# A change to a kernel

A Trainium2 kernel in Tile. Each change is traced through the code before it is run; then its result is given, and at the end why.

## The inputs

From the reference program:

~~~python
kernel_name = 'mk_macaron_d1_jaxref_r8_fc1be9'
def setup_inputs(seed: int=0):
    np.random.seed(seed)
    _w = jnp.asarray
    def _L0_attn_setup():
        import jax, jax.numpy as jnp
        import numpy as np
        import math
        D_MODEL = 128
        N_HEADS = 16
        D_HEAD = D_MODEL // N_HEADS
        BLOCK = 256
        ROPE_BASE = 10000.0
        B, N = (2, 256)
        HEAD_TYPES = np.arange(N_HEADS) % 4
        PI_BITS = (HEAD_TYPES >> 1 & 1).astype(np.float32)
        E_BITS = (HEAD_TYPES & 1).astype(np.float32)
        def _rotate(t, cos, sin):
            t1 = t[..., 0::2]
            t2 = t[..., 1::2]
            r1 = t1 * cos - t2 * sin
            r2 = t1 * sin + t2 * cos
            return jnp.stack([r1, r2], axis=-1).reshape(t.shape)
        key = jax.random.key(seed)
        k1, k2, k3 = jax.random.split(key, 3)
        x = jax.random.normal(k1, (B, N, D_MODEL), dtype=jnp.float32)
        w_qkv = jax.random.normal(k2, (D_MODEL, 3 * D_MODEL), dtype=jnp.float32) * D_MODEL ** (-0.5)
        w_o = jax.random.normal(k3, (D_MODEL, D_MODEL), dtype=jnp.float32) * D_MODEL ** (-0.5)
        log_xi = jnp.full((N_HEADS,), math.log(BLOCK / 8.0), dtype=jnp.float32)
        return {'x': x, 'w_qkv': w_qkv, 'w_o': w_o, 'log_xi': log_xi}
    _L0_attn_in = _L0_attn_setup()
    def _L0_ffn_setup():
        import jax, jax.numpy as jnp
        import numpy as np
        D_MODEL = 128
        D_FF = 512
        NUM_EXPERTS = 8
        TOP_K = 2
        BATCH = 4
        SEQ = 256
        key = jax.random.key(seed)
        ks = jax.random.split(key, 8)
        s = 0.02
        x = jax.random.normal(ks[0], (BATCH, SEQ, D_MODEL), dtype=jnp.float32)
        router_w = jax.random.normal(ks[1], (D_MODEL, NUM_EXPERTS), dtype=jnp.float32) * s
        router_b = jnp.zeros((NUM_EXPERTS,), dtype=jnp.float32)
        W1 = jax.random.normal(ks[2], (NUM_EXPERTS, D_MODEL, D_FF), dtype=jnp.float32) * s
        b1 = jnp.zeros((NUM_EXPERTS, D_FF), dtype=jnp.float32)
        W2 = jax.random.normal(ks[3], (NUM_EXPERTS, D_FF, D_MODEL), dtype=jnp.float32) * s
        b2 = jnp.zeros((NUM_EXPERTS, D_MODEL), dtype=jnp.float32)
        return {'x': x, 'router_w': router_w, 'router_b': router_b, 'W1': W1, 'b1': b1, 'W2': W2, 'b2': b2}
    _L0_ffn_in = _L0_ffn_setup()
    _d = {'L0_attn_x': _L0_attn_in['x'], 'L0_attn_w_qkv': _L0_attn_in['w_qkv'], 'L0_attn_w_o': _L0_attn_in['w_o'], 'L0_attn_log_xi': _L0_attn_in['log_xi'], 'L0_ffn_router_w': _L0_ffn_in['router_w'], 'L0_ffn_router_b': _L0_ffn_in['router_b'], 'L0_ffn_W1': _L0_ffn_in['W1'], 'L0_ffn_b1': _L0_ffn_in['b1'], 'L0_ffn_W2': _L0_ffn_in['W2'], 'L0_ffn_b2': _L0_ffn_in['b2']}
    _x0 = _d['L0_attn_x']
    _d['L0_attn_x'] = jax.random.normal(jax.random.fold_in(jax.random.key(seed), 1), (8, 512, 128), dtype=_x0.dtype)
    del _x0
    return _d
~~~

## The kernel

This version passes the check below. Parts that the changes do not touch are left out, as marked.

~~~python
from collections import deque
from contextlib import ExitStack, contextmanager
from functools import partial
import concourse.bass as bass
import concourse.tile as tile
from concourse import mybir
from concourse.bass import ts
from concourse.masks import make_causal_mask, make_identity, make_lower_triangular
from concourse._compat import with_exitstack
FP = mybir.dt.float32
BF = mybir.dt.bfloat16
I32 = mybir.dt.int32
AF = mybir.ActivationFunctionType
ALU = mybir.AluOpType
AX = mybir.AxisListType
PSUM = bass.MemoryType.PSUM
SP = mybir.EngineType.SP
P = 128
B, N, D = 8, 512, 128
T = N // P
H, DH = 16, 8
G = H // 4
SLOT = 32
E, FF = 8, 512
C = FF // P
LN_EPS = 1e-5
MASKED = -1e30
COL_POS = 8
COL_MAX = 9
SUM_LIMIT = 2.0**60
W_LIMIT = 1e15
LARGEST = 3.4e38
ROOMS = [(2, 384), (3, 512), (3, 512)]
CAP = max(cap for _, cap in ROOMS)
CT = CAP // P
STOP = object()
def common_constants(nc, const, aps, names):
    w = {}
    rw_sb = const.tile([P, E], FP, name=f"rw_{names}")
    nc.scalar.dma_start(rw_sb, aps["router_w"])
    rb_sb = const.tile([P, E], FP, name=f"rb_{names}")
    nc.scalar.dma_start(rb_sb, aps["router_b"].partition_broadcast(P))
    b1_sb = const.tile([E * C, P], FP, name=f"b1_{names}")
    nc.scalar.dma_start(b1_sb, aps["b1"].rearrange("e (c p) -> (e c) p", p=P))
    b2_sb = const.tile([E, D], FP, name=f"b2_{names}")
    nc.scalar.dma_start(b2_sb, aps["b2"])
    w1_sb = const.tile([P, E, FF], FP, name=f"w1_{names}")
    w2_sb = const.tile([P, E, C, D], FP, name=f"w2_{names}")
# ... lines 49 to 51 left out
    wqkv_sb = const.tile([P, 3 * D], FP, name=f"wqkv_{names}")
    nc.scalar.dma_start(wqkv_sb, aps["w_qkv"])
    wo_sb = const.tile([P, D], FP, name=f"wo_{names}")
    nc.scalar.dma_start(wo_sb, aps["w_o"])
    rope_sb = const.tile([P, 2, T, DH], FP, name=f"rope_{names}")
    nc.scalar.dma_start(rope_sb, aps["rope"])
    pos_sb = const.tile([P, T], FP, name=f"pos_{names}")
    nc.scalar.dma_start(pos_sb, aps["pos"])
    xi_sb = const.tile([P, H], FP, name=f"xi_{names}")
    nc.scalar.dma_start(xi_sb, aps["log_xi"].partition_broadcast(P))
    ident = const.tile([P, P], FP, name=f"ident_{names}")
    make_identity(nc, ident)
    sel = const.tile([E, E, P], FP, name=f"sel_{names}")
# ... lines 65 to 69 left out
    before = const.tile([P, E, E], FP, name=f"before_{names}")
# ... lines 71 to 75 left out
    neg_half = const.tile([P, T], FP, name=f"neg_half_{names}")
    nc.gpsimd.memset(neg_half, -0.5)
    nc.scalar.activation(xi_sb, xi_sb, AF.Exp)
    decay = const.tile([P, H], FP, name=f"decay_{names}")
# ... lines 80 to 87 left out
class General:
    def __init__(self, tc, ctx, aps, names, nb):
        self.tc, self.nc, self.names, self.nb = tc, tc.nc, names, nb
        nc = self.nc
        def pool(name, bufs, **kw):
            return ctx.enter_context(tc.tile_pool(name=f"{name}_{names}", bufs=bufs, **kw))
# ... lines 94 to 106 left out
        b1T = const.tile([P, E * C], FP, name=f"b1T_{names}")
        b1_ps = self.ps_t.tile([P, 512], FP, tag="tr", name=f"b1ps_{names}")
# ... lines 109 to 111 left out
        self.causal = const.tile([P, P], FP, name=f"causal_{names}")
        make_causal_mask(nc, self.causal, mask_val=MASKED)
        self.causal_T = const.tile([P, P], FP, name=f"causalT_{names}")
        make_lower_triangular(nc, self.causal_T, val=MASKED, diag=False)
        self.qpads, self.kpads, self.vpads = [], [], []
        for i in range(nb):
            q_ = const.tile([P, T, H, SLOT], FP, name=f"qpad_{i}_{names}")
            k_ = const.tile([P, T, H, SLOT], FP, name=f"kpad_{i}_{names}")
            v_ = const.tile([P, T, H, SLOT], FP, name=f"vpad_{i}_{names}")
# ... lines 121 to 132 left out
    def layernorm_T(self, xt, key):
        nc, small = self.nc, self.small
        stats = small.tile([P, T, 6], FP, tag="stats", name=f"stats_{key}")
        mv = small.tile([P, T, 2], FP, tag="mv", name=f"mv_{key}")
# ... lines 137 to 140 left out
        var = small.tile([P, T], FP, tag="var", name=f"var_{key}")
        nc.vector.tensor_scalar(var, mv[:, :, 1], LN_EPS, None, ALU.add)
        rstd = small.tile([P, T], FP, tag="rstd", name=f"rstd_{key}")
        nc.gpsimd.tensor_tensor(rstd, var, self.neg_half, ALU.pow)
        xn = self.p2.tile([P, T, D], FP, tag="xn", name=f"xn_{key}")
# ... lines 146 to 150 left out
        tp = self.ps_t.tile([P, N], FP, tag="tr", name=f"xnT_ps_{key}")
        for t in range(T):
            nc.tensor.transpose(tp[:, ts(t, P)], xn[:, t, :], self.ident)
        xnT = self.p2.tile([P, N], FP, tag="xnT", name=f"xnT_{key}")
        nc.vector.tensor_copy(xnT, tp)
        return xnT
    def router(self, xnT, key):
        nc, small = self.nc, self.small
        lp = self.ps_t.tile([P, 512], FP, tag="tr", name=f"lg_ps_{key}")
# ... lines 160 to 163 left out
        lg = small.tile([P, T, E], FP, tag="lg", name=f"lg_{key}")
# ... lines 165 to 170 left out
        gt = small.tile([P, T, E, E], FP, tag="gt", name=f"gt_{key}")
        eq = small.tile([P, T, E, E], FP, tag="eq", name=f"eq_{key}")
# ... lines 173 to 178 left out
        rank = small.tile([P, T, E], FP, tag="rank", name=f"rank_{key}")
        nc.vector.tensor_reduce(rank, gt, AX.X, ALU.add)
        top = small.tile([P, T], FP, tag="top", name=f"top_{key}")
        nc.vector.tensor_reduce(top, lg, AX.X, ALU.max)
        ex = small.tile([P, T, E], FP, tag="ex", name=f"ex_{key}")
# ... lines 184 to 188 left out
        tot = small.tile([P, T], FP, tag="tot", name=f"tot_{key}")
        nc.vector.tensor_reduce(tot, ex, AX.X, ALU.add)
        nc.vector.reciprocal(tot, tot)
        gates = small.tile([P, T, E], FP, tag="gates", name=f"gates_{key}")
# ... lines 193 to 195 left out
        gp = self.ps_t.tile([P, N], FP, tag="tr", name=f"gT_ps_{key}")
        for t in range(T):
            nc.tensor.transpose(gp[:E, ts(t, P)], gates[:, t, :], self.ident)
        gT = self.p2.tile([E, N], FP, tag="gT", name=f"gT_{key}")
        nc.vector.tensor_copy(gT, gp[:E, :])
        return gT
    def ffn(self, xt, dst, key):
# ... lines 203 to 205 left out
        bp = self.ps_t.tile([P, N], FP, tag="tr", name=f"b2_ps_{key}")
        nc.tensor.matmul(bp, self.b2_sb, gT, start=True, stop=True)
        acc = self.p2.tile([P, N], FP, tag="acc", name=f"acc_{key}")
        nc.scalar.copy(acc, bp)
        def up(e):
            h = self.p2.tile([P, C, N], FP, tag="h", name=f"h_{key}_{e}")
            for cc in range(C // 2):
                z = self.ps_big.tile([P, 2, N], FP, tag="big", name=f"z_{key}_{e}_{cc}")
# ... lines 214 to 228 left out
        def down(e, h):
            gbp = self.ps_t.tile([P, N], FP, tag="tr", name=f"gb_ps_{key}_{e}")
            nc.tensor.matmul(gbp, self.sel[:, e, :], gT, start=True, stop=True)
            gb = self.p3.tile([P, N], FP, tag="gb", name=f"gb_{key}_{e}")
            nc.scalar.copy(gb, gbp)
            y = self.ps_y.tile([P, N], FP, tag="y", name=f"y_{key}_{e}")
# ... lines 235 to 238 left out
            yg = self.p2.tile([P, N], FP, tag="yg", name=f"yg_{key}_{e}")
# ... lines 240 to 246 left out
        op = self.ps_t.tile([P, T, D], FP, tag="tr", name=f"accT_ps_{key}")
# ... lines 248 to 250 left out
    def qkv_slots(self, xt, key, i):
# ... lines 252 to 254 left out
        qkv = self.p2.tile([P, T, 3 * D], FP, tag="qkv", name=f"qkv_{key}")
        for t in range(T):
            pp = self.ps_t.tile([P, 512], FP, tag="tr", name=f"qkv_ps_{key}_{t}")
# ... lines 258 to 267 left out
        r = [self.p1.tile(shape, FP, tag=f"r{j}", name=f"r{j}_{key}") for j in range(4)]
# ... lines 269 to 280 left out
    def slots_T(self, pad, g, dst_name, tag, copy):
        tp = self.ps_t.tile([P, N], FP, tag="tr", name=f"{dst_name}_ps")
        for t in range(T):
            self.nc.tensor.transpose(
                tp[:, ts(t, P)],
                pad[:, t, 4 * g : 4 * g + 4, :].rearrange("p h s -> p (h s)"),
                self.ident,
            )
        dst = self.p2.tile([P, N], FP, tag=tag, name=dst_name)
        copy(dst, tp)
        return dst
    def scores_shifted(self, key, g, i, o):
# ... lines 293 to 296 left out
        for qt in range(T):
            n = (qt + 1) * P
            for pr in range(2):
                s = self.ps_big.tile([P, 2, N], FP, tag="big", name=f"s_{key}_{g}_{qt}_{pr}")
# ... lines 301 to 316 left out
        for kt in range(T):
            n = N - kt * P
            for pr in range(2):
                st = self.ps_big.tile(
# ... lines 321 to 332 left out
                ee = self.p3.tile([P, 2, N], FP, tag="ee", name=f"ee_{key}_{g}_{kt}_{pr}")
# ... lines 334 to 341 left out
    def attention(self, xt, dst, key, i):
        nc = self.nc
        self.qkv_slots(xt, key, i)
        o_tok = self.p2.tile([P, T, D], FP, tag="o_tok", name=f"o_tok_{key}")
        for g in range(G):
            o = self.ps_o.tile([P, N], FP, tag="o", name=f"o_{key}_{g}")
            self.scores_shifted(key, g, i, o)
            oT = self.p2.tile([P, N], FP, tag="oT", name=f"oT_{key}_{g}")
            nc.scalar.copy(oT, o)
            op = self.ps_t.tile([P, T, 4, SLOT], FP, tag="tr", name=f"otok_ps_{key}_{g}")
# ... lines 352 to 355 left out
            rec = self.small.tile([P, T, 4], FP, tag="rec", name=f"rec_{key}_{g}")
# ... lines 357 to 361 left out
        tp = self.ps_t.tile([P, N], FP, tag="tr", name=f"aT_ps_{key}")
        for t in range(T):
            nc.tensor.transpose(tp[:, ts(t, P)], o_tok[:, t, :], self.ident)
        aT = self.p2.tile([P, N], FP, tag="oT", name=f"aT_{key}")
        nc.scalar.copy(aT, tp)
        pp = self.ps_t.tile([P, T, D], FP, tag="tr", name=f"proj_ps_{key}")
# ... lines 368 to 372 left out
def general_path(tc, aps):
    with ExitStack() as ctx:
        s = General(tc, ctx, aps, "gen", 1)
        nc = tc.nc
        with tc.For_i(0, B, 1) as b:
            xt = s.xp.tile([P, T, D], FP, tag="x", name="x_gen")
            nc.sync.dma_start(xt, aps["x"][bass.ds(b, 1)].rearrange("o (t p) d -> p (o t) d", p=P))
            x1 = s.xo.tile([P, T, D], FP, tag="x1", name="x1_gen")
            s.ffn(xt, x1, "gf")
            x2 = s.xo.tile([P, T, D], FP, tag="x2", name="x2_gen")
            s.attention(x1, x2, "ga", 0)
            x3 = s.xo.tile([P, T, D], FP, tag="x3", name="x3_gen")
# ... lines 385 to 389 left out
    def __init__(self, seqs, cap, key, xs, ys):
        self.seqs, self.cap, self.key, self.xs, self.ys = seqs, cap, key, xs, ys
        self.ct = cap // P
        self.parts = [(t, min(3 if cap > 4 * P else 4, self.ct - t))
                      for t in range(0, self.ct, 3 if cap > 4 * P else 4)]
        self.placed = 0
        self.pieces = E * (len(self.parts) * (1 + C) + self.ct) + 1
class InTurn:
    def __init__(self, main):
        self.main = main
    def __getattr__(self, name):
        op = getattr(self.main.nc.gpsimd, name)
        def call(*args, **kw):
            ins = op(*args, **kw)
            self.main.in_turn(ins.ins)
            if name == "indirect_dma_start":
                self.main.behind_mark(ins.ins)
            return ins
        return call
class Main:
    def __init__(self, tc, ctx, aps):
        self.tc, self.nc, self.aps = tc, tc.nc, aps
        nc = self.nc
        def pool(name, bufs, **kw):
            return ctx.enter_context(tc.tile_pool(name=name, bufs=bufs, **kw))
# ... lines 415 to 423 left out
        self.jobs, self.mark = deque(), None
        self.adds, self.unit = deque(), 0
        const = self.const
        self.x = [const.tile([P, T, D], FP, name=f"x_{b}") for b in range(B)]
        def load(name, shape, src, engine=nc.sync):
            t = const.tile(shape, FP, name=name)
            engine.dma_start(t, src)
            return t
# ... lines 432 to 434 left out
        zeros = self.zeros = const.tile([P, CT, D], FP, name="zeros")
# ... lines 436 to 442 left out
        self.w1_sb = const.tile([P, E, FF], FP, name="w1_sb")
        self.w2_sb = const.tile([P, E, C, D], FP, name="w2_sb")
        self.b2_sb = const.tile([P, E, D], FP, name="b2_sb")
# ... lines 446 to 460 left out
        self.ident = ident = const.tile([P, P], FP, name="ident")
        make_identity(nc, ident)
        self.before = before = const.tile([P, E, E], FP, name="before")
# ... lines 464 to 468 left out
        self.neg_half = const.tile([P, T], FP, name="neg_half")
        nc.gpsimd.memset(self.neg_half, -0.5)
        self.earlier = const.tile([P, P], BF, name="earlier")
# ... lines 472 to 476 left out
        self.keep = const.tile([P, P], FP, name="keep")
# ... lines 478 to 482 left out
        self.ones = const.tile([P, P], BF, name="ones")
        nc.gpsimd.memset(self.ones, 1.0)
        self.ones_f = const.tile([P, 1], FP, name="ones_f")
        nc.gpsimd.memset(self.ones_f, 1.0)
        self.number = const.tile([P, E], FP, name="number")
# ... lines 488 to 491 left out
        self.counts = const.tile([1, 6, E], FP, name="counts")
        self.recs = const.tile([P, B, G, T, 4], FP, name="recs")
        self.ops, self.o_tok, self.normal, self.whole = {}, {}, {}, {}
    @contextmanager
    def banks(self, *pools):
        self.phase += 1
        with ExitStack() as ctx:
            for name, bufs in pools:
                setattr(self, f"ps_{name}", ctx.enter_context(
                    self.tc.tile_pool(name=f"ps_{name}_{self.phase}", bufs=bufs, space=PSUM)
                ))
            yield
    def in_turn(self, ins, scatter=False):
        last, scatters = self.turn
        for before in [last] if scatter else [last, *scatters]:
            if before is not None:
                self.tc.add_manual_dep(
                    ins, before.name,
                    mybir.DependencyInfo(
                        mybir.DependencyClass.NoSync, mybir.DependencyReason.DATA
                    ),
                    reason="order of the program",
                )
        self.turn = (last, [*scatters, ins]) if scatter else (ins, [])
    def behind_mark(self, ins):
        if self.mark is not None:
            self.tc.add_manual_dep(
                ins, self.mark.name,
                mybir.DependencyInfo(mybir.DependencyClass.Sync, mybir.DependencyReason.DATA),
                reason="transfers kept apart",
            )
    def transfer(self, second=False):
        if self.jobs and (
            not second or len(self.jobs) > 4 or any(urgent for urgent, _ in self.jobs)
        ):
            self.jobs.popleft()[1]()
    def additions(self):
        while self.adds and self.adds[0][0] <= self.unit:
            self.adds.popleft()[1]()
    def bank(self, shape, name):
        return self.ps_m.tile(shape, FP, tag="m", name=name)
    def bias_columns(self):
        nc = self.nc
        self.b1T = self.const.tile([P, E * C], FP, name="b1T")
        b1_ps = self.bank([P, 512], "b1_ps")
        nc.tensor.transpose(b1_ps[:, : E * C], self.b1_sb, self.ident[: E * C, : E * C])
        nc.vector.tensor_copy(self.b1T, b1_ps[:, : E * C])
    def load_x(self, *seqs):
        for b in seqs:
            self.nc.sync.dma_start(self.x[b], self.aps["x"][b].rearrange("(t p) d -> p t d", p=P))
    def clear(self, i):
        cap = ROOMS[i][1]
        self.nc.sync.dma_start(
            self.xs[i][: E * cap, :].rearrange("(p e r) d -> p e r d", p=P, e=E),
            self.zeros[:, : cap // P].unsqueeze(1).to_broadcast([P, E, cap // P, D]),
        )
    def slots(self):
        const = self.const
        self.qpad = const.tile([P, T, H, SLOT], FP, name="qpad")
        self.kpad = const.tile([P, T, H, SLOT], FP, name="kpad")
        self.vpads = [const.tile([P, T, H, SLOT], FP, name=f"vpad_{i}") for i in range(2)]
        for t_ in (self.qpad, self.kpad, *self.vpads):
            self.nc.scalar.copy(
                t_.rearrange("p t h s -> p (t h s)"),
                self.zeros[:, 0, 0:1].to_broadcast([P, T * H * SLOT]),
            )
    def attention_constants(self):
        nc, const = self.nc, self.const
        pos_sb, xi_sb = self.pos_sb, self.xi_sb
        nc.scalar.activation(xi_sb, xi_sb, AF.Exp)
        decay = const.tile([P, H], FP, name="decay")
        nc.vector.reciprocal(decay, xi_sb)
        nc.vector.memset(decay.rearrange("p (a two) -> p a two", two=2)[:, :, 0], 0.0)
        ndp = const.tile([P, T, H], FP, name="ndp")
        for t in range(T):
            nc.vector.tensor_scalar(
                ndp[:, t, :], decay, pos_sb[:, t : t + 1], -1.0, ALU.mult, ALU.mult
            )
        for t in range(T):
            self.pool.tensor_copy(self.qpad[:, t, :, COL_POS], decay)
        self.pool.tensor_copy(self.qpad[:, :, :, COL_MAX], ndp)
        nc.vector.tensor_copy(
            self.kpad[:, :, :, COL_POS], pos_sb.unsqueeze(2).to_broadcast([P, T, H])
        )
        self.pool.memset(self.kpad[:, :, :, COL_MAX], 1.0)
        for v_ in self.vpads:
            self.pool.memset(v_[:, :, :, DH], 1.0)
    def layernorm(self, xt, key):
        nc, small = self.nc, self.small
        stats = small.tile([P, T, 6], FP, tag="stats", name=f"stats_{key}")
        mv = small.tile([P, T, 2], FP, tag="mv", bufs=3, name=f"mv_{key}")
# ... lines 583 to 587 left out
        var = small.tile([P, T], FP, tag="var", name=f"var_{key}")
        nc.vector.tensor_scalar(var, mv[:, :, 1], LN_EPS, None, ALU.add)
        rstd = small.tile([P, T], FP, tag="rstd", bufs=3, name=f"rstd_{key}")
        self.pool.tensor_tensor(rstd, var, self.neg_half, ALU.pow)
        yield
        xn = self.p3.tile([P, T, D], FP, tag="xn", name=f"xn_{key}")
        for t in range(T):
# ... lines 595 to 597 left out
            )
        yield
        return xn
    def normalise(self, b):
        self.normal[b] = yield from self.layernorm(self.x[b], f"n{b}")
    def transposed(self, xn, key, copy):
        nc = self.nc
        tp = self.bank([P, N], f"xnT_ps_{key}")
        for t in range(T):
            nc.tensor.transpose(tp[:, ts(t, P)], xn[:, t, :], self.ident)
        xnT = self.p2.tile([P, N], FP, tag="xnT", name=f"xnT_{key}")
        copy(xnT, tp)
        return xnT
    def open_group(self, seqs, cap, i, key):
        const = self.const
        g = Group(seqs, cap, key, self.xs[i], self.ys[i])
        assert len(seqs) <= ROOMS[i][0] and cap <= ROOMS[i][1]
        g.to = const.tile([P, len(g.seqs), T, 2], I32, name=f"to_{key}")
        g.back = const.tile([P, len(g.seqs), T, 2], I32, name=f"back_{key}")
        g.gates = const.tile([P, len(g.seqs), T, 2], FP, name=f"gates_{key}")
        g.seen = const.tile([P, E], BF, name=f"seen_{key}")
        return g
    def route(self, g, i, urgent=False):
# ... lines 621 to 623 left out
        if b in self.normal:
            xn = self.normal.pop(b)
        else:
            xn = yield from self.layernorm(self.x[b], key)
        xnT = self.transposed(xn, key, nc.vector.tensor_copy)
        yield
        lp = self.bank([P, 512], f"lg_ps_{key}")
        for t in range(T):
# ... lines 632 to 634 left out
        lg = small.tile([P, T, E], FP, tag="lg", name=f"lg_{key}")
# ... lines 636 to 641 left out
        gt = small.tile([P, T, E, E], FP, tag="gt", name=f"gt_{key}")
        eq = small.tile([P, T, E, E], FP, tag="eq", name=f"eq_{key}")
# ... lines 644 to 649 left out
        rank = small.tile([P, T, E], FP, tag="rank", name=f"rank_{key}")
        yield
        nc.vector.tensor_reduce(rank, gt, AX.X, ALU.add)
        mask = small.tile([P, T, E], BF, tag="mask", name=f"mask_{key}")
# ... lines 654 to 664 left out
        if i > 0:
            nc.tensor.matmul(
                pos, self.ones, g.seen.unsqueeze(1).to_broadcast([P, T, E]),
                start=False, stop=True,
            )
        posb = small.tile([P, T, E], FP, tag="posb", name=f"posb_{key}")
# ... lines 671 to 674 left out
        sm = small.tile([P, T, 2, E], FP, tag="sm", name=f"sm_{key}")
# ... lines 676 to 680 left out
        nc.vector.tensor_scalar(g.back[:, i], g.to[:, i], E * g.cap - 1, None, ALU.min)
        def scatter(t, r):
            ins = nc.gpsimd.indirect_dma_start(
                out=g.xs[:, :],
                out_offset=bass.IndirectOffsetOnAxis(ap=g.to[:, i, t, r : r + 1], axis=0),
                in_=xn[:, t, :], in_offset=None,
            ).ins
            tc.declare_no_dep(ins, group=f"xs_{g.key}", reason="no row has two tokens")
            tc.add_to_no_dep_group(f"xs_{g.key}", ins)
            self.in_turn(ins, scatter=True)
            self.behind_mark(ins)
            g.placed += 1
        for t in range(T):
            for r in range(2):
                self.jobs.append((urgent, partial(scatter, t, r)))
        with nc.allow_low_precision(reason="counts of at most 32, exact in bf16"):
# ... lines 697 to 699 left out
            else:
                more = small.tile([P, E], BF, tag="more", name=f"more_{key}")
                nc.vector.tensor_reduce(more, by_e, AX.X, ALU.add)
                nc.vector.tensor_tensor(g.seen, g.seen, more, ALU.add)
        yield
        top = small.tile([P, T], FP, tag="top", name=f"top_{key}")
        nc.vector.tensor_reduce(top, lg, AX.X, ALU.max)
        ex = small.tile([P, T, E], FP, tag="ex", name=f"ex_{key}")
# ... lines 708 to 710 left out
        nc.scalar.activation(ex, ex, AF.Exp)
        yield
        nc.vector.scalar_tensor_tensor(ex, rank, 1.0, ex, ALU.is_equal, ALU.mult)
        e2 = small.tile([P, T], FP, tag="e2", name=f"e2_{key}")
        nc.vector.tensor_reduce(e2, ex, AX.X, ALU.max)
        tot = small.tile([P, T], FP, tag="tot", name=f"tot_{key}")
        nc.vector.tensor_scalar(tot, e2, 1.0, 2.0, ALU.add, ALU.mult)
        nc.vector.reciprocal(g.gates[:, i, :, 0], tot)
        nc.vector.tensor_tensor(g.gates[:, i, :, 1], g.gates[:, i, :, 0], e2, ALU.mult)
        yield
    def close_group(self, g, k):
        assert g.placed == 2 * T * len(g.seqs)
        nc = self.nc
        cp = self.bank([P, 512], f"cnt_ps_{g.key}")
        nc.tensor.matmul(cp[:1, :E], self.ones[:, 0:1], g.seen, start=True, stop=True)
        nc.vector.tensor_scalar(self.counts[:, k], cp[:1, :E], -float(g.cap), None, ALU.add)
    def experts(self, g):
        nc = self.nc
        key = g.key
        def fetch(e):
            xb = self.fp.tile([P, CT, D], FP, tag="xb", bufs=4, name=f"xb_{key}_{e}")
            nc.sync.dma_start(
                xb[:, : g.ct], g.xs[: E * g.cap, :].rearrange("(t p e) d -> e p t d", p=P, e=E)[e]
            )
            return xb
        def up(e, xb):
            xT = self.fp.tile([P, CAP], FP, tag="xT", name=f"xT_{key}_{e}")
            h = self.fp.tile([P, C, CAP], FP, tag="h", name=f"h_{key}_{e}")
            def turn(t0, nt):
                n0, n = t0 * P, nt * P
                tp = self.bank([P, N], f"xbT_ps_{key}_{e}_{t0}")
                for t in range(nt):
                    nc.tensor.transpose(tp[:, ts(t, P)], xb[:, t0 + t, :], self.ident)
                if self.evac == "act":
                    nc.scalar.copy(xT[:, n0 : n0 + n], tp[:, :n])
                else:
                    nc.vector.tensor_copy(xT[:, n0 : n0 + n], tp[:, :n])
# ... lines 748 to 765 left out
        def down(e, h):
            ys = self.fp.tile([P, CT, D], FP, tag="ysb", name=f"ysb_{key}_{e}")
# ... lines 768 to 812 left out
    def combine(self, g, i, dst=None, urgent=False, ahead=False):
        nc = self.nc
        b = g.seqs[i]
        x = self.x[b]
        self.whole[b] = False
        def add(t, yts):
            for r in range(2):
                nc.vector.scalar_tensor_tensor(
                    x[:, t, :], yts[r], g.gates[:, i, t, r : r + 1], x[:, t, :],
                    ALU.mult, ALU.add,
                )
            if t == T - 1:
                self.whole[b] = True
                if dst is not None:
                    nc.sync.dma_start(dst[b].rearrange("(t p) d -> p t d", p=P), x)
        yts = {}
        def gather(t, r):
            yt = self.yp.tile([P, D], FP, tag=f"yt{r}", name=f"yt_{g.key}_{b}_{t}_{r}")
            self.pool.indirect_dma_start(
                out=yt[:, :], out_offset=None, in_=g.ys[:, :],
                in_offset=bass.IndirectOffsetOnAxis(
                    ap=g.back[:, i, t, r : r + 1], axis=0
                ),
            )
            yts[t, r] = yt
            if r == 1:
                self.adds.append((self.unit + 2, partial(add, t, [yts[t, 0], yts[t, 1]])))
        new = [(urgent, partial(gather, t, r)) for t in range(T) for r in range(2)]
        if ahead:
            self.jobs.extendleft(reversed(new))
        else:
            self.jobs.extend(new)
        yield
    def project(self, b):
        nc = self.nc
        vpad = self.vpads[b % 2]
        key = f"a{b}"
        assert self.whole[b], b
        xn = yield from self.layernorm(self.x[b], key)
        xnT = self.transposed(xn, key, nc.vector.tensor_copy)
        yield
        qkv = self.p1.tile([P, T, 3 * D], FP, tag="qkv", name=f"qkv_{key}")
        for t in range(T):
            pp = self.bank([P, 512], f"qkv_ps_{key}_{t}")
            nc.tensor.matmul(
                pp[:, : 3 * D], xnT[:, ts(t, P)], self.wqkv_sb, start=True, stop=True
            )
            nc.scalar.copy(qkv[:, t, :], pp[:, : 3 * D])
            if t % 2:
                yield
        half = qkv[:, :, : 2 * D].rearrange("p t (a f) -> p t a f", f=32)
        t1 = half[:, :, :, 16:32:2]
        t2 = half[:, :, :, 17:32:2]
        shape = [P, T, 2 * G, DH]
        cos = self.rope_sb[:, 0].unsqueeze(2).to_broadcast(shape)
        sin = self.rope_sb[:, 1].unsqueeze(2).to_broadcast(shape)
        r = [self.p1.tile(shape, FP, tag=f"r{j}", name=f"r{j}_{key}") for j in range(4)]
        self.pool.tensor_tensor(r[0], t1, cos, ALU.mult)
        self.pool.tensor_tensor(r[1], t2, sin, ALU.mult)
        self.pool.tensor_tensor(r[2], t1, sin, ALU.mult)
        yield
        self.pool.tensor_tensor(r[3], t2, cos, ALU.mult)
        self.pool.tensor_tensor(t1, r[0], r[1], ALU.subtract)
        self.pool.tensor_tensor(t2, r[2], r[3], ALU.add)
        heads = qkv.rearrange("p t (s h d) -> p t s h d", s=3, d=DH)
        nc.vector.tensor_copy(vpad[:, :, :, :DH], heads[:, :, 2])
        yield
        nc.vector.tensor_scalar(
            self.qpad[:, :, :, :DH], heads[:, :, 0], float(DH) ** -0.5, None, ALU.mult
        )
        nc.vector.tensor_copy(self.kpad[:, :, :, :DH], heads[:, :, 1])
        yield
    def operands(self, b, g):
        for pad, name, copy in (
            (self.qpad, "qT", self.nc.vector.tensor_copy), (self.kpad, "kT", self.nc.scalar.copy)
        ):
            tp = self.bank([P, N], f"{name}_ps_{b}_{g}")
            for t in range(T):
                self.nc.tensor.transpose(
                    tp[:, ts(t, P)],
                    pad[:, t, 4 * g : 4 * g + 4, :].rearrange("p h s -> p (h s)"),
                    self.ident,
                )
            dst = self.p2.tile([P, N], FP, tag=name, name=f"{name}_{b}_{g}")
            copy(dst, tp)
            self.ops[b, g, name] = dst
            yield
    STEPS = [[(0, 0)], [(1, 0)], [(2, 0), (3, 256)]]
    def scores(self, b, g, s):
# ... lines 902 to 905 left out
        st = self.ps_st.tile([P, 4, N], FP, tag="st", name=f"st_{b}_{g}_{s}")
# ... lines 907 to 913 left out
        ee = self.p2.tile([P, 4, N], FP, tag="ee", name=f"ee_{b}_{g}_{s}")
# ... lines 915 to 918 left out
    def causal(self, s, ee, pr):
        parts = self.STEPS[s]
        d = ee.rearrange("p h (a c) -> p h a c", c=256)[:, 2 * pr : 2 * pr + 2, : len(parts), :P]
        ins = self.nc.vector.tensor_tensor(
            d, d,
            self.keep.unsqueeze(1).unsqueeze(1).to_broadcast([P, 2, len(parts), P]), ALU.min,
        )
        self.mark = ins.ins
    def values(self, b, g, s, ee):
        if s == 0:
            self.o = self.ps_o.tile([P, N], FP, tag="o", name=f"o_{b}_{g}")
# ... lines 930 to 939 left out
        oT = self.p2.tile([P, N], FP, tag="oT", name=f"oT_{b}_{g}")
        self.nc.scalar.copy(oT, self.o)
        return oT
    def outputs(self, b, g, oT):
        nc = self.nc
        if g == 0:
            self.o_tok[b] = self.p2.tile([P, T, D], FP, tag="o_tok", name=f"o_tok_{b}")
# ... lines 947 to 957 left out
    def finish(self, b):
        nc = self.nc
        tp = self.bank([P, N], f"aT_ps_{b}")
        for t in range(T):
            nc.tensor.transpose(tp[:, ts(t, P)], self.o_tok[b][:, t, :], self.ident)
        aT = self.p2.tile([P, N], FP, tag="oT", name=f"aT_{b}")
        nc.scalar.copy(aT, tp)
        yield
        pp = self.bank([P, T, D], f"proj_ps_{b}")
        for t in range(T):
            nc.tensor.matmul(
                pp[:, t, :], aT[:, ts(t, P)], self.wo_sb, start=True, stop=True
            )
        nc.vector.tensor_tensor(self.x[b], pp, self.x[b], ALU.add)
        yield
    def verdict(self, bad):
        nc = self.nc
        nr = B * G * T * 4
        flat = self.recs.rearrange("p b g t h -> p (b g t h)")
        spare = self.p1.tile([P, T * 3 * D], FP, tag="qkv", name="spare")
        okay, wok = spare[:, : nr + 3 * D], spare[:, nr + 3 * D : nr + 6 * D]
        nc.vector.tensor_scalar(okay[:, :nr], flat, 1.0 / SUM_LIMIT, None, ALU.is_ge)
        nc.vector.scalar_tensor_tensor(
            okay[:, :nr], flat, SUM_LIMIT, okay[:, :nr], ALU.is_le, ALU.mult
        )
        nc.vector.tensor_scalar(wok, self.wqkv_sb, -W_LIMIT, None, ALU.is_ge)
        nc.vector.scalar_tensor_tensor(
            okay[:, nr:], self.wqkv_sb, W_LIMIT, wok, ALU.is_le, ALU.mult
        )
        cnt = self.const.tile([P, 1], FP, name="okay_cnt")
        nc.vector.tensor_reduce(cnt, okay, AX.X, ALU.add)
        cp = self.bank([P, 512], "okay_ps")
        nc.tensor.matmul(cp[:1, :1], cnt, self.ones_f, start=True, stop=True)
        over = self.const.tile([1, 1], FP, name="over")
        nc.vector.tensor_reduce(
            over, self.counts.rearrange("o k e -> o (k e)"), AX.X, ALU.max
        )
        nc.vector.tensor_scalar(over, over, 0.5, None, ALU.is_gt)
        nc.vector.scalar_tensor_tensor(
            bad, cp[:1, :1], float(P * (nr + 3 * D)) - 0.5, over, ALU.is_lt, ALU.max
        )
@with_exitstack
# ... lines 1000 to 1015 left out
):
# ... lines 1017 to 1021 left out
    flags = ctx.enter_context(tc.tile_pool(name="flags", bufs=1))
    bad = flags.tile([1, 1], I32, name="bad")
    def run(*streams):
        for s in streams:
            for _ in s:
                pass
    def weave(*streams):
        steps = sorted(
            (a + (b - a) * (j + 0.5) / n, k)
            for k, (_, n, a, b) in enumerate(streams) for j in range(n)
        )
        for _, k in steps:
            next(streams[k][0], None)
        run(*(st[0] for st in streams))
    def take(stream, n):
        for _ in range(n):
            if next(stream, STOP) is STOP:
                return
            yield
    def chain(*streams):
        for s in streams:
            yield from s
    with ExitStack() as main:
# ... lines 1045 to 1048 left out
        }))
        f0 = m.open_group([0, 1], 384, 0, "f0")
        f1 = m.open_group([2, 3, 4], 512, 1, "f1")
        f2 = m.open_group([5, 6, 7], 512, 2, "f2")
        g0 = m.open_group([0, 1, 2], 512, 1, "g0")
        g1 = m.open_group([3, 4, 5], 512, 2, "g1")
        g2 = m.open_group([6, 7], 384, 0, "g2")
        order = [f0, f1, f2, g0, g1, g2]
        place = {True: {}, False: {}}
        for g in order:
            for i, b in enumerate(g.seqs):
                place[g.key[0] == "f"][b] = (g, i)
        def close(g):
            m.close_group(g, order.index(g))
        def opened(g):
            pieces = m.experts(g)
            next(pieces)
            return pieces
        def step(*streams):
            for st in streams:
                next(st, None)
        def transfers(n):
            for _ in range(n):
                m.transfer()
        units = [(b, g, s) for b in range(B) for g in range(G) for s in range(len(m.STEPS))]
        per = len(m.STEPS)
        seq = G * per
        first, core, tail, ends = -28, len(units), 111, 127
        due = {}
        def at(u, stream, steps, each=1):
            for k in range(0, steps, each):
                due.setdefault(u + k // each, []).append((stream, min(each, steps - k)))
        def routed(u, g, i, urgent=False):
            r = m.route(g, i, urgent)
            if g is not f1:
                at(u, r, 3)
                u += 3
            at(u, r, 6, 2)
        def combined(u, g, i, dst=None, urgent=False, ahead=False):
            at(u, m.combine(g, i, dst, urgent, ahead), 1)
        plan = [
            (f0, first, first, -15), (f1, -17, -15, 7), (f2, 5, 7, 41), (g0, 50, 52, 86),
            (g1, 85, 87, tail - 1), (g2, tail - 2, tail - 1, ends),
        ]
        fills = {}
        def surround(n, att):
            m.unit = n
            now = None
            for g, fetch, start, end in plan:
                if n == fetch:
                    close(g)
                    fills[g.key] = [opened(g), g.pieces]
                if n == end:
                    run(fills[g.key][0])
                if start <= n < end:
                    now, until = fills[g.key], end
            quota = min(now[1], -(-now[1] // (until - n))) if now else 0
            fill = now[0] if now else iter(())
            if now:
                now[1] -= quota
            if att:
                ee = m.scores(*units[n])
            last, m.oT = m.oT, None
            if m.held is not None:
                got = m.values(*m.held)
                if got is not None:
                    m.oT = (*m.held[:2], got)
            m.held = (*units[n], ee) if att else None
            m.evac = "dve" if att else "act"
            run(take(fill, 1 if quota else 0))
            m.evac = "act"
            if att:
                m.causal(units[n][2], ee, 0)
            m.transfer()
            if last is not None:
                m.outputs(*last)
            if att:
                m.causal(units[n][2], ee, 1)
            m.additions()
            work = due.pop(n, [])
            todo = max(quota - 1, 0)
            for k, (stream, steps) in enumerate(work):
                some = todo // (len(work) - k + 1)
                run(take(stream, steps))
                run(take(fill, some))
                todo -= some
            run(take(fill, todo))
            m.transfer(second=True)
        m.held = m.oT = None
        with m.banks(("m", 8)):
            n = [m.normalise(b) for b in range(5)]
            r = [m.route(f0, 0), m.route(f0, 1), m.route(f1, 0)]
            step(n[0], n[0], n[1], n[1], n[0], n[0])
            step(r[0], n[1], n[1], r[0], r[1], r[0], r[0])
            transfers(8)
            step(r[1], r[1], r[1], n[2], n[2], n[3], n[3], n[4], n[4])
            transfers(8)
            step(r[0], r[0], r[1], r[1], n[2], n[2], r[2], n[3], n[3], r[2], n[4], n[4], r[2], r[2])
            transfers(8)
            run(*r, *n)
            m.bias_columns()
            routed(first, f1, 1, urgent=True)
            routed(first + 2, f1, 2, urgent=True)
            routed(first + 1, f2, 0, urgent=True)
            combined(-15, f0, 0, urgent=True, ahead=True)
            routed(-15, f2, 1, urgent=True)
            combined(-11, f0, 1)
            routed(-8, f2, 2, urgent=True)
            at(-9, m.project(0), 9)
            at(-1, m.operands(0, 0), 2, 2)
            for b in range(B):
                u = b * seq
                if b == 2:
                    combined(8, f1, 0, urgent=True)
                elif b > 2:
                    combined(u - (19 if b == 5 else 20), *place[True][b], urgent=b == 5)
                if b > 0:
                    at(u - (9 if b == 1 else 10), m.project(b), 9)
                for g in range(G):
                    v = u + g * per
                    if g == 0 and b > 0:
                        at(v - 1, m.operands(b, g), 2, 2)
                    elif g > 0:
                        at(v - 2, m.operands(b, g), 2)
                at(u + seq + 2, m.finish(b), 2)
                routed(u + seq + 4, *place[False][b], urgent=b in (2, 5, 7))
            for i in range(3):
                combined(87, g0, i, out, urgent=True)
                combined(tail, g1, i, out, urgent=True)
            for u in range(first, 0):
                surround(u, False)
                if u == first:
                    m.attention_constants()
                    m.load_x(5, 6, 7)
                    m.clear(2)
        with m.banks(("st", 1), ("o", 1), ("m", 3)):
            for u in range(core + 2):
                surround(u, u < core)
        with m.banks(("m", 8)):
            for u in range(core + 2, ends):
                surround(u, False)
                if u == tail:
                    m.verdict(bad)
            run(fills["g2"][0])
            assert not due, due
            for i in range(2):
                run(m.combine(g2, i, out))
            m.mark = None
            while m.jobs:
                m.transfer()
                m.unit += 1
                m.additions()
            m.unit += 2
            m.additions()
    flag = nc.values_load(
        bad[0:1, 0:1], min_val=0, max_val=1,
        skip_runtime_bounds_check_because="a comparison gives 0 or 1",
    )
    with tc.If(flag > 0):
        general_path(tc, aps)
_INS = [
# ... lines 1210 to 1212 left out
def _shape_constants():
    import numpy as np
    p = np.arange(N, dtype=np.float32)
    inv_freq = np.float32(10000.0) ** (-(np.arange(0, DH, 2, dtype=np.float32) / DH))
    theta = (p[:, None] * inv_freq[None, :].astype(np.float32)).astype(np.float64)
    table = np.stack([np.cos(theta), np.sin(theta)])
    table = np.concatenate([table, table], axis=-1).reshape(2, T, P, DH)
    rope = np.ascontiguousarray(table.transpose(2, 0, 1, 3)).astype(np.float32)
    return rope, np.ascontiguousarray(p.reshape(T, P).T)
def kernel(**inputs):
# ... lines 1223 to 1232 left out
    for name, a in given:
        arrays[f"in_{name}_dram"] = a
        args.append(
            nc.dram_tensor(
# ... lines 1237 to 1239 left out
    args.append(nc.dram_tensor("out_0_dram", (B, N, D), FP, kind="ExternalOutput").ap())
# ... lines 1241 to 1245 left out
~~~

## The check

Each version is built for the chip and then run in the instruction-level simulator with its race detector on. The run must end, and the outputs must be finite and agree with the reference within bounds. A version can fail by a data race, a semaphore race, a deadlock, NaN or inf, wrong values, a read of memory that it has not written, or a refusal by the build. The simulator fills memory that was never written with NaN and refuses most reads of bytes that still belong to an earlier tile. Tile gives a tile its slot at its first write; tiles of one tag take their slots in the order in which the code first writes them, while other ready work may be reordered; a deadlock over slots is found when the kernel is built. The race detector takes semaphore waits and drains, with what follows from them, as order. Queue order serves between TensorE's matmuls and transposes, except in the row-tile case below; on another engine it does not order a compute instruction's write after an earlier compute instruction's read, whatever the distance. It also counts as data races, when nothing orders them, two engines on one PSUM bank and 32-partition quadrant, reads included; two matmuls from different row tiles of one tiling mode into one bank and quadrant; and two Pool instructions in which different Q7 cores both read or both write the same 16 partitions, the cores being counted from each operand's start partition. A wait on an engine's compute instruction covers its earlier compute instructions. Most reads of SBUF or PSUM bytes last written under another tensor's name are refused, padding included.

## Change 1, to the kernel above

~~~diff
--- before.py
+++ after.py
@@ -520,6 +520,12 @@
                 mybir.DependencyInfo(mybir.DependencyClass.Sync, mybir.DependencyReason.DATA),
                 reason="transfers kept apart",
             )
+    def enter(self, transfers, urgent, ahead):
+        new = [(urgent, transfer) for transfer in transfers]
+        if ahead:
+            self.jobs.extendleft(reversed(new))
+        else:
+            self.jobs.extend(new)
     def transfer(self, second=False):
         if self.jobs and (
             not second or len(self.jobs) > 4 or any(urgent for urgent, _ in self.jobs)
@@ -617,7 +623,7 @@
         g.gates = const.tile([P, len(g.seqs), T, 2], FP, name=f"gates_{key}")
         g.seen = const.tile([P, E], BF, name=f"seen_{key}")
         return g
-    def route(self, g, i, urgent=False):
+    def route(self, g, i, urgent=False, ahead=False):
         nc, small, tc = self.nc, self.small, self.tc
         b = g.seqs[i]
         key = f"{g.key}_{b}"
@@ -690,9 +696,7 @@
             self.in_turn(ins, scatter=True)
             self.behind_mark(ins)
             g.placed += 1
-        for t in range(T):
-            for r in range(2):
-                self.jobs.append((urgent, partial(scatter, t, r)))
+        self.enter([partial(scatter, t, r) for t in range(T) for r in range(2)], urgent, ahead)
         with nc.allow_low_precision(reason="counts of at most 32, exact in bf16"):
             by_e = mask.rearrange("p t e -> p e t")
             if i == 0:
@@ -837,11 +841,7 @@
             yts[t, r] = yt
             if r == 1:
                 self.adds.append((self.unit + 2, partial(add, t, [yts[t, 0], yts[t, 1]])))
-        new = [(urgent, partial(gather, t, r)) for t in range(T) for r in range(2)]
-        if ahead:
-            self.jobs.extendleft(reversed(new))
-        else:
-            self.jobs.extend(new)
+        self.enter([partial(gather, t, r) for t in range(T) for r in range(2)], urgent, ahead)
         yield
     def project(self, b):
         nc = self.nc
@@ -986,6 +986,7 @@
         )
         cnt = self.const.tile([P, 1], FP, name="okay_cnt")
         nc.vector.tensor_reduce(cnt, okay, AX.X, ALU.add)
+        yield
         cp = self.bank([P, 512], "okay_ps")
         nc.tensor.matmul(cp[:1, :1], cnt, self.ones_f, start=True, stop=True)
         over = self.const.tile([1, 1], FP, name="over")
@@ -996,6 +997,7 @@
         nc.vector.scalar_tensor_tensor(
             bad, cp[:1, :1], float(P * (nr + 3 * D)) - 0.5, over, ALU.is_lt, ALU.max
         )
+        yield
 @with_exitstack
 def macaron_kernel(
     ctx: ExitStack,
@@ -1073,22 +1075,22 @@
         units = [(b, g, s) for b in range(B) for g in range(G) for s in range(len(m.STEPS))]
         per = len(m.STEPS)
         seq = G * per
-        first, core, tail, ends = -28, len(units), 111, 127
+        first, core, tail, ends = -29, len(units), 113, 129
         due = {}
         def at(u, stream, steps, each=1):
             for k in range(0, steps, each):
                 due.setdefault(u + k // each, []).append((stream, min(each, steps - k)))
-        def routed(u, g, i, urgent=False):
-            r = m.route(g, i, urgent)
+        def routed(u, g, i, urgent=False, ahead=False):
+            r = m.route(g, i, urgent, ahead)
             if g is not f1:
                 at(u, r, 3)
                 u += 3
-            at(u, r, 6, 2)
+            at(u, r, 6)
         def combined(u, g, i, dst=None, urgent=False, ahead=False):
             at(u, m.combine(g, i, dst, urgent, ahead), 1)
         plan = [
-            (f0, first, first, -15), (f1, -17, -15, 7), (f2, 5, 7, 41), (g0, 50, 52, 86),
-            (g1, 85, 87, tail - 1), (g2, tail - 2, tail - 1, ends),
+            (f0, first, first, -16), (f1, -18, -16, 6), (f2, 4, 6, 43), (g0, 52, 54, 89),
+            (g1, 87, 89, tail - 1), (g2, tail - 2, tail - 1, ends),
         ]
         fills = {}
         def surround(n, att):
@@ -1137,7 +1139,7 @@
         m.held = m.oT = None
         with m.banks(("m", 8)):
             n = [m.normalise(b) for b in range(5)]
-            r = [m.route(f0, 0), m.route(f0, 1), m.route(f1, 0)]
+            r = [m.route(f0, 0), m.route(f0, 1), m.route(f1, 0), m.route(f1, 1, True)]
             step(n[0], n[0], n[1], n[1], n[0], n[0])
             step(r[0], n[1], n[1], r[0], r[1], r[0], r[0])
             transfers(8)
@@ -1145,41 +1147,40 @@
             transfers(8)
             step(r[0], r[0], r[1], r[1], n[2], n[2], r[2], n[3], n[3], r[2], n[4], n[4], r[2], r[2])
             transfers(8)
-            run(*r, *n)
+            step(r[2], r[2], r[3], r[3], r[3], r[3])
+            run(*r[:3], *n)
             m.bias_columns()
-            routed(first, f1, 1, urgent=True)
-            routed(first + 2, f1, 2, urgent=True)
-            routed(first + 1, f2, 0, urgent=True)
-            combined(-15, f0, 0, urgent=True, ahead=True)
-            routed(-15, f2, 1, urgent=True)
-            combined(-11, f0, 1)
-            routed(-8, f2, 2, urgent=True)
-            at(-9, m.project(0), 9)
+            m.load_x(5, 6, 7)
+            at(first, r[3], 2)
+            routed(first, f1, 2, urgent=True)
+            routed(first, f2, 0, urgent=True)
+            combined(-16, f0, 0, urgent=True, ahead=True)
+            routed(-17, f2, 1, urgent=True)
+            combined(-13, f0, 1)
+            routed(-10, f2, 2, urgent=True)
+            at(-10, m.project(0), 9)
             at(-1, m.operands(0, 0), 2, 2)
             for b in range(B):
                 u = b * seq
                 if b == 2:
-                    combined(8, f1, 0, urgent=True)
+                    combined(6, f1, 0, urgent=True, ahead=True)
                 elif b > 2:
-                    combined(u - (19 if b == 5 else 20), *place[True][b], urgent=b == 5)
+                    combined(u - (17 if b == 5 else 21), *place[True][b], urgent=b == 5, ahead=b == 5)
                 if b > 0:
-                    at(u - (9 if b == 1 else 10), m.project(b), 9)
+                    at(u - 11, m.project(b), 9)
                 for g in range(G):
-                    v = u + g * per
-                    if g == 0 and b > 0:
-                        at(v - 1, m.operands(b, g), 2, 2)
-                    elif g > 0:
-                        at(v - 2, m.operands(b, g), 2)
+                    if b + g > 0:
+                        at(u + g * per - 2, m.operands(b, g), 2)
                 at(u + seq + 2, m.finish(b), 2)
-                routed(u + seq + 4, *place[False][b], urgent=b in (2, 5, 7))
+                routed(u + seq + 4, *place[False][b], urgent=b in (2, 5, 6, 7), ahead=b == 7)
             for i in range(3):
-                combined(87, g0, i, out, urgent=True)
+                combined(89, g0, i, out, urgent=True)
                 combined(tail, g1, i, out, urgent=True)
+            at(tail, m.verdict(bad), 2)
             for u in range(first, 0):
                 surround(u, False)
                 if u == first:
                     m.attention_constants()
-                    m.load_x(5, 6, 7)
                     m.clear(2)
         with m.banks(("st", 1), ("o", 1), ("m", 3)):
             for u in range(core + 2):
@@ -1187,8 +1188,6 @@
         with m.banks(("m", 8)):
             for u in range(core + 2, ends):
                 surround(u, False)
-                if u == tail:
-                    m.verdict(bad)
             run(fills["g2"][0])
             assert not due, due
             for i in range(2):
~~~

### Trace

1. The hunks, in the diff's order.
- `enter` is new. It appends jobs, or with `ahead` puts them at the left of `self.jobs`. `combine` used the same expression inline.
- `route` gains `ahead`, and its eight scatters go through `enter`. Its xs rows, `g.to` indices and tiles are unchanged.
- `verdict` becomes a generator with two yields. It touches `spare` (tag qkv), `okay_cnt`, one "m" bank, `counts` and `bad`.
- `first, tail, ends` become -29, 113, 129, and `plan` shifts.
- `routed` takes one route step per unit instead of two.
- `r[3]` (f1, sequence 3) runs four steps in the prologue and two at `first`.
- `load_x(5, 6, 7)` moves before the loop. The combine, project, operands and route units move.
- `verdict` moves into `due` at `tail`.

2. Does `verdict` run in full? `at(tail, m.verdict(bad), 2)` takes one step at 113 and one at 114. The second step runs the matmul and the write of `bad` and stops at the last yield. `counts` row 5 is written by `close(g2)` at tail-2 = 111, before the read at 114. `recs` is written by attention's `outputs`, which are over after unit 97. `bad` is therefore written before `values_load`. Closed.

3. Is `x[5]` loaded before use? `routed(first, f2, 0)` starts the layernorm of sequence 5 in unit -29, before the block after `surround(first)`. `m.load_x(5, 6, 7)` now stands before the loop, so the write comes first in the program and Tile orders the read after it. `clear(2)` is emitted after unit -29, and the first f2 scatters are entered at -23.

4. Which step of `route` enters the scatters? The visible yields number five and `at(u, r, 6)` implies six, so one is in left-out lines. The prologue steps `r[0]` four times before its `transfers(8)`, so entry is at step 4 at the latest. Step 4 is used below.

5. Prologue. `n[3]` gets four steps, so `self.normal[3]` exists before `r[3]` starts. `r[2]` has passed step 4, so `g.seen` holds sequence 2 before `r[3]` reads it. `r[3]` passes step 4 before `route(f1, 2)` begins, so `seen` stays in order.

6. Does `assert g.placed == 2 * T * len(g.seqs)` hold for f1 at -18? With urgent jobs each unit pops two.
- f1,1: eight jobs wait at -29 and are gone at -26.
- f1,2 enters at -26 and drains -25..-22.
- f2,0 enters at -23 and drains -21..-18.
- f1 has 24 by -22. Closed.

7. Does `assert self.whole[b]` hold for `project(0)` at -10? f0 ends at -16, where `run(fills[...])` precedes the work. The eight gathers go in ahead: one at -16, three by -15, five by -14, seven by -13, and the eighth at the first transfer of -12. Its add is due at -10, and `m.additions()` stands before the work of that unit. It holds exactly, with no unit spare.

8. The f2 count. f0,1 gathers enter at -13 and finish at -8. f2,1 enters at -11 and finishes at -4. f2,2 enters at -4 and finishes at 0. `close(f2)` at 4 finds 24. Sequence 1 is whole at -6, while `project(1)` starts at 1.

9. The remaining whole flags.
- b=2: gathers ahead at 6, last at 10, added at 12; project at 13.
- b=3: entered 15; non-urgent second pops stop at four left; last at 21, added 23; project at 25.
- b=4: entered 27 behind one g0 scatter; last at 33, added 35; project at 37.
- b=5: f2 ends at 43; gathers ahead, last at 47, added 49; project at 49, again after `additions`.
- b=6: entered 51, last 57, added 59; project at 61.
- b=7: entered 63, last 69, added 71; project at 73.
All hold.

10. The later closes.
- g0 at 52: g0,2 enters at 46, and its last scatter is the first transfer of 51.
- g1 at 87: g1,2 enters at 82, last at 86.
- g2 at 111: 24 gathers from 89 last until 101. g2,0, entered at 94, ends at 105. g2,1 enters at 106 and ends at 110, giving 16.
Every `ahead` entry meets an empty queue, so no gather pair is split.

11. Pads. `project(b)` at u-11 writes qpad and kpad in its ninth step, u-3. `operands(b-1, 3)` reads them at u-5 and u-4, and `operands(b, 0)` at u-2 and u-1. For b=0 the last write is at -2 and the read at -1. Is a qT slot short? The tile of (b-1, 2) serves scores up to u-4, so two slots suffice at u-2.

12. Slots of tag "xn". The `p3` size is left out; three is tested. The sixth tile (f2,0, unit -27) follows n2, scattered in the prologue. f2,1 at -15 follows n3, done at -26. At -8 f2,2 follows n4 (done -22) and project 0 follows f2,0 (done -18). Project 1 at 3 follows f2,1, done at -4. Later, project 4 at 39 follows g0,0, done at 27. No first write precedes the emission of a reader it needs.

13. `xnT` at -7: f2,2 and project 0 are both live, which needs two slots. The earlier schedule also had both live at -5, so `p2` holds two. In `small`, f1,2 reads `lg` at -25 and `rank` at -24; f2,0 writes those no earlier than the same units and stands later in `due`, so even one slot serves.

14. Does slower routing hold a PSUM bank over a yield? `lp`'s copy and the `pos` evacuation are partly left out, as is the sixth yield. The printed banks (`transposed`, `operands`, `finish`) are emptied in the step that fills them. In `verdict` the bank is allocated after the yield. The hidden yield cannot be judged.

15. DRAM rooms. g0 writes ys[1] from 54, while f1's gathers end at 33. g1 writes ys[2] from 89, while f2's end at 69. g1's scatters into xs[2] begin at 58, after f2's reads end at 43. `fetch` for g1 at 87 now overlaps g0's last two units, as f1 and f2 do with their predecessors. The `xb` use inside `experts` is partly left out, but g0's quota there is smaller than f1's.

16. Weighing. No fault appears. The riskiest places are `project(0)` at -10 and `project(5)` at 49, which read x just after its last add; `m.additions()` before the work closes both. What remains is the unseen yield in `route` with three "m" banks. The forecast is a pass.

Verdict before the run: it passes the check (chance of passing: 88 in 100).

### Result

The version passed the check. It also gave the right result on a Trainium2 chip.

## Why change 1 passed

A near version read memory that it had not written, or went out of bounds:

~~~text
RuntimeError: Attempt to read data for sbuf tensor x_5_85 (id: 12) accessed memory that's uninitialized
~~~

From that version to this one:

~~~diff
--- before.py
+++ after.py
@@ -1151,4 +1151,5 @@
             run(*r[:3], *n)
             m.bias_columns()
+            m.load_x(5, 6, 7)
             at(first, r[3], 2)
             routed(first, f1, 2, urgent=True)
@@ -1181,5 +1182,4 @@
                 if u == first:
                     m.attention_constants()
-                    m.load_x(5, 6, 7)
                     m.clear(2)
         with m.banks(("st", 1), ("o", 1), ("m", 3)):
~~~

The load of sequences 5 to 7 could have broken most easily. `routed(first, f2, 0, urgent=True)` now puts the first step of f2's route into unit -29. `f2 = m.open_group([5, 6, 7], 512, 2, "f2")` makes that sequence 5. `self.normal` holds only sequences 0 to 4, so the route calls `self.layernorm(self.x[b], key)` on x[5].

In this version `m.load_x(5, 6, 7)` follows `m.bias_columns()`, before the unit loop. The DMA that writes x[5] is therefore traced first, and Tile makes the read wait for it.

The near version kept that call under `if u == first:`, behind `surround(u, False)`, which already traces the layernorm step of unit -29. Its message names `x_5_85` as uninitialized, which is this tile. The reading instruction is likely in the statistics lines, which are left out.

In the kernel before the change the same late load was safe: `first` was -28 and f2's route began at `first + 1`, one unit after the load.

The deciding rule comes from the language's dependency tracking and the message: a read depends only on writes traced earlier, so a load traced afterwards cannot supply it. The chip ran this version correctly; the near version on a chip is not run.

The trace in hindsight. Step 3 decided it: it placed f2's first layernorm in unit -29 and the load before the loop, exactly what separates the two versions. Step 16 names the additions before `project(0)` and `project(5)` as riskiest; they are tight, and recounting gives -10 and 49 again. Step 1 is false in one detail: `at(first, r[3], 2)` has `each=1`, so it runs one step of `r[3]` at -29 and one at -28, not two at `first`; nothing later in the trace rests on it. Steps 4 and 14 rested on a hidden yield, step 12 on an assumed three slots, step 13 on pool sizes and step 15 on left-out `experts` lines. The pass settles that this schedule builds and runs with those slots and banks; it does not show the slot counts or where the hidden yield stands.

To carry over. When a schedule change starts a stream earlier, find the first unit that reads each input tile and check that its load is traced before the reading instruction, not merely within the same unit.
